# A change to a kernel

A Trainium2 kernel in raw Bass. Each change is traced through the code before it is run; then its result is given, and at the end why.

## The inputs

From the reference program:

~~~python
kernel_name = 'mk_gnn_ffn_d2_gnn_r8_84a425'
~~~

The reference program's inputs, by name, type and shape:

~~~text
x: float32 [12500, 256]
src: int32 [200000]
dst: int32 [200000]
edge_weight: float32 [200000]
L0_gnn_W: float32 [256, 256]
L0_gnn_b: float32 [256]
L0_ffn_gate_w: float32 [256, 8]
L0_ffn_gate_b: float32 [8]
L0_ffn_w1: float32 [8, 256, 1024]
L0_ffn_b1: float32 [8, 1024]
L0_ffn_w2: float32 [8, 1024, 256]
L0_ffn_b2: float32 [8, 256]
L1_gnn_W: float32 [256, 256]
L1_gnn_bias: float32 [256]
L1_gnn_gamma: float32 [256]
L1_gnn_beta: float32 [256]
L1_ffn_W_gat: float32 [256, 16]
L1_ffn_att_src: float32 [4, 4]
L1_ffn_att_dst: float32 [4, 4]
L1_ffn_b_gat: float32 [16]
L1_ffn_ln_gamma: float32 [16]
L1_ffn_ln_beta: float32 [16]
L1_ffn_W1: float32 [4, 256, 512]
L1_ffn_b1: float32 [4, 512]
L1_ffn_W2: float32 [4, 512, 256]
L1_ffn_b2: float32 [4, 256]
L1_ffn_edge_index: int32 [2, 131072]
~~~

## The kernel

This version passes the check below. Parts that the changes do not touch are left out, as marked.

~~~python
import concourse.bass as bass
from concourse import mybir
from contextlib import ExitStack
from collections import namedtuple
F32, I32, BF16, U16 = mybir.dt.float32, mybir.dt.int32, mybir.dt.bfloat16, mybir.dt.uint16
ALU, ACT, AX = mybir.AluOpType, mybir.ActivationFunctionType, mybir.AxisListType
P = 128
N, D = 12500, 256
TILES = -(-N // P)
NPAD = TILES * P
BUCKETS = TILES + 1
GROUP = 7
GROUPS = TILES // GROUP
# ... lines 14 to 17 left out
ECH = -(-(-(-EDGES // P)) // LANES) * LANES
GCH = GEDGES // P
GREC = GCH + TILES
# ... lines 21 to 23 left out
EPAIRS = -(-(-(-EDGES // P) + TILES) // LANES) * LANES
EBLK = -(-EPAIRS // P)
EXPERTS, CAP, HID = 8, -(-5 * N // (4 * 8)), 1024
SLOTS = 2048
GEXP, GHID, HEADS = 4, 512, 4
# ... lines 29 to 40 left out
    def sb(self, name, shape, dt):
        return self.ctx.enter_context(self.nc.sbuf_tensor(f"{name}_{self.nc.next_id()}", shape, dt))
    def ps(self, name, shape, dt=F32):
        return self.ctx.enter_context(self.nc.psum_tensor(f"{name}_{self.nc.next_id()}", shape, dt))
    def sem(self, name):
        s = self.nc.alloc_semaphore(f"{name}_{self.nc.next_id()}")
        self.sems.append(s)
        return s
# ... lines 49 to 57 left out
    def __init__(self, eng, sem, base=0, once=None):
        self.eng, self.sem, self.base, self.n, self.once = eng, sem, base, 0, once
    def __call__(self, *instructions):
        for ins in instructions:
# ... lines 62 to 67 left out
def hold(eng, once, sem, value):
    reg = eng.to_reg(value)
    eng.wait_ge(once, 1)
    eng.wait_ge(sem, reg)
# ... lines 72 to 76 left out
def bc(ap, n, axis=2):
    a = ap.unsqueeze(axis)
    shape = list(a.shape)
    shape[axis] = n
    return a.to_broadcast(shape)
# ... lines 82 to 87 left out
            def link(ins):
                n[0] += 1
                ins.then_inc(done, 1)
                pool.wait_ge(done, n[0])
# ... lines 92 to 105 left out
    xv = x.rearrange("(g j p) d -> g p j d", j=GROUP, p=P)
# ... lines 107 to 110 left out
        xt = [s.sb(f"xt{h}", [P, 2, P], F32) for h in range(2)]
# ... lines 112 to 114 left out
        out_ps = [s.ps(f"out_ps{h}", [P, 512]) for h in range(2)]
        loaded = [s.sem(f"loaded{g}") for g in range(GROUPS)]
        stored = [s.sem(f"stored{h}") for h in range(2)]
        var_done, std_done, normed, chain, turned, copied, multiplied, made, zeros, offset = (s.sem(n) for n in (
            "var_done", "std_done", "normed", "chain", "turned", "copied", "multiplied", "made", "zeros", "offset"))
        rows = lambda g: slice(g * GROUP, (g + 1) * GROUP)
# ... lines 121 to 136 left out
                def moments(g):
                    dve.wait_ge(loaded[g], 16)
                    for j in range(GROUP):
                        link(nc.vector.bn_stats(stats[:, j, :], agg[:, g * GROUP + j, :]))
                        link(nc.vector.bn_aggr(mv[:, g % 2, j, :], stats[:, j, :]))
                    dve.sem_inc(var_done, 1)
# ... lines 143 to 154 left out
            def _(pool):
                for g in range(GROUPS):
                    pool.wait_ge(normed, (g + 1) * GROUP)
                    nc.gpsimd.tensor_tensor(agg[:, rows(g), :], agg[:, rows(g), :], bc(k.b0[:, :], GROUP, 1), ALU.add).then_inc(offset, 1)
            @block.tensor
            def _(pe):
                def turn(t):
                    pe.wait_ge(normed, t + 1)
                    if t >= 2:
                        pe.wait_ge(copied, t - 1)
                    for c in range(2):
                        ins = nc.tensor.transpose(xt_ps[t % 2][:, c, :], f[t // GROUP % 2][:, t % GROUP, c * P:(c + 1) * P], k.ident[:, :])
                    ins.then_inc(turned, 1)
# ... lines 168 to 182 left out
                def turn(t):
                    act.wait_ge(turned, t + 1)
                    if t >= 2:
                        act.wait_ge(multiplied, t - 1)
                    nc.scalar.activation(xt[t % 2][:, :, :], xt_ps[t % 2][:, :, :], ACT.Copy).then_inc(copied, 1)
# ... lines 188 to 202 left out
        B = BUCKETS
# ... lines 204 to 208 left out
        self.first, self.pairs, self.begin, self.rel, self.drel, self.sel = (
            s.sb(n, [P, B], F32) for n in ("first", "pairs", "begin", "rel", "drel", "sel"))
        self.tcol, self.ccol, self.tint = s.sb("tcol", [P, EBLK], F32), s.sb("ccol", [P, EBLK], F32), s.sb("tint", [P, 3 * EBLK + 2], I32)
        self.gcol, self.lcol = s.sb("gcol", [P, 2], F32), s.sb("lcol", [P, 2], F32)
        self.counted, self.summed, self.planned, self.kept = (s.sem(n) for n in ("counted", "summed", "planned", "kept"))
# ... lines 214 to 226 left out
    B, n = BUCKETS, w.parts
# ... lines 228 to 264 left out
        loaded, packed, chain = s.sem("loaded"), s.sem("packed"), s.sem("chain")
# ... lines 266 to 268 left out
            def _(sp):
                sp.dma_start(raw[0:parts, :, :], a["dst"][0:ECH, :].rearrange("(p c) e -> p c e", c=per)).then_inc(loaded, 16)
                sort_loads(sp, e, a["src"][0:ECH, :], a["dst"][0:ECH, :], a["w"][0:ECH, :], packed)
                plan_store(sp, w, plan)
            @block.tensor
            def _(pe):
                plan_sums(nc, pe, k, w)
            @block.vector
            def _(dve):
                link = Chain(dve, chain)
                dve.wait_ge(loaded, 16)
                plan_columns(nc, dve, link, k, w, plan, raw[0:parts, :, :])
                sort_packs(nc, dve, link, k, e, ECH, packed)
E_FREE, G_FREE = 11, 11
# ... lines 283 to 285 left out
    for phase in range(1, free + 8):
# ... lines 287 to 308 left out
        self.chain, self.held, self.turned = s.sem("sort_chain"), s.sem("sort_held"), s.sem("sort_turned")
        self.steps = list(sort_steps(free))
        self.links, self.swaps, self.turns = [0], [0], [0]
# ... lines 312 to 316 left out
    def phase(self, phase):
        return self.steps.index(("flip", phase)) if phase <= self.free + 7 else len(self.steps)
# ... lines 319 to 322 left out
    flat = lambda v: v.rearrange("r e -> (r e)").rearrange("(p n) -> p n", p=P)
    count = high.shape[0]
# ... lines 325 to 353 left out
    link = Chain(dve, w.chain, w.links[first])
# ... lines 355 to 388 left out
def sort_holds(eng, copy, w, first, last):
    for i in range(first, last):
        step, by = w.steps[i]
        if step == "swap":
            if i:
                eng.wait_ge(w.chain, w.links[i])
            pay = w.pay[:, :].rearrange("p (m h d) -> p m h d", h=2, d=by)
            copy(w.spare[:, :].rearrange("p (m d) -> p m d", d=by), pay[:, :, 0, :]).then_inc(w.held, 1)
# ... lines 397 to 401 left out
        src = (key if is_key else w.pay)[:, at]
# ... lines 403 to 409 left out
        self.chain, self.made, self.stored = s.sem("rec_chain"), s.sem("rec_made"), s.sem("rec_stored")
        self.plan, self.columns = plan, Planner(s, self.parts, w.n // P, sums)
def records_on_vector(nc, dve, k, w, r):
    link = Chain(dve, r.chain)
# ... lines 414 to 431 left out
        packed, filled, chain = s.sem("packed"), s.sem("filled"), s.sem("chain")
# ... lines 433 to 435 left out
            def _(sp):
                sort_loads(sp, w, a["gdst"], a["gsrc"], None, packed)
            @block.gpsimd
            def _(pool):
                for v in (high, low):
                    nc.gpsimd.iota(v[:, GCH:GREC], pattern=[[P, TILES]], base=0, channel_multiplier=1).then_inc(filled, 1)
                    nc.gpsimd.memset(v[:, GREC:w.n], NPAD).then_inc(filled, 1)
# ... lines 443 to 464 left out
        turned = [s.ps(f"turned{n}", [P, 3, P]) for n in range(2)]
        gathered, made, transposed, copied, tiles, spare, owned = (s.sem(n) for n in ("gathered", "made", "transposed", "copied", "tiles", "spare", "owned"))
# ... lines 467 to 469 left out
            def _(pool):
                for b in range(nb):
                    for n, r in enumerate(sources.rows):
                        pool.indirect_dma_start(out=got[n][:, b, :], out_offset=None, in_=r,
                                                in_offset=bass.IndirectOffsetOnAxis(ap=plan.chunk[:, b:b + 1], axis=0)).then_inc(gathered, 16)
# ... lines 475 to 508 left out
            def _(pe):
                for b in range(nb):
                    if b >= 2:
                        pe.wait_ge(copied, nf * (b - 1))
                    for f in range(nf):
                        pe.wait_ge(made, nf * b + f + 1)
                        nc.tensor.transpose(turned[b % 2][:, f, :], asf[:, b % 2, f, :], k.ident[:, :]).then_inc(transposed, 1)
def aggregate_edges(nc, k, table, q, agg, begun, w, first, last, clear, tally=None):
    groups = EPAIRS // BANKS
    SPAN = RING * BANKS
    share = lambda g: first + (last - first) * min(g, groups - 2) // (groups - 2)
    with Stage(nc) as s:
        rows = s.sb("rows", [P, SPAN, D], F32)
# ... lines 522 to 524 left out
        if tally:
            COLS = 5
            tallies = -(-GCH // COLS)
            hot, count_ps = s.sb("hot", [P, 2, COLS, 2, P], BF16), s.ps("count_ps", [P, 512])
            hot_done, tallied, worded = s.sem("hot_done"), s.sem("tallied"), s.sem("worded")
            cols = lambda g: range(g * COLS, min((g + 1) * COLS, GCH))
        sort_ps = [part[:, h, :] for h in range(2)]
        gathered = [s.sem(f"gathered{u}") for u in range(SPAN)]
        ready, squared, marked, spread_done, multiplied, added, landed, freed = (s.sem(n) for n in (
            "ready", "squared", "marked", "spread_done", "multiplied", "added", "landed", "freed"))
        cleared = [s.sem(f"cleared{h}") for h in range(2)]
        with nc.Block() as block:
# ... lines 537 to 565 left out
            def _(pool):
                for c in range(ECH):
                    u = c % SPAN
                    if c >= SPAN and u % BANKS == 0:
                        pool.wait_ge(freed, (c - SPAN) // BANKS + 1)
                    pool.indirect_dma_start(out=rows[:, u, :], out_offset=None, in_=table,
                                            in_offset=bass.IndirectOffsetOnAxis(ap=q.row[:, c:c + 1], axis=0)).then_inc(gathered[u], 16)
# ... lines 573 to 649 left out
def turn_weights(nc, k, pairs):
    with Stage(nc) as s:
        nat = s.sb("nat", [P, 2, D], F32)
        turned = [s.ps(f"turned{n}", [P, P]) for n in range(2)]
        loaded, transposed, copied = s.sem("loaded"), s.sem("transposed"), s.sem("copied")
        with nc.Block() as block:
            @block.sync
            def _(sp):
                for n, (w, _) in enumerate(pairs):
                    if n:
                        sp.wait_ge(transposed, 4 * n)
                    sp.dma_start(nat[:, :, :], w.rearrange("(c p) i -> p c i", p=P)).then_inc(loaded, 16)
            @block.tensor
            def _(pe):
                for m in range(4 * len(pairs)):
                    c, i = m % 4 // 2, m % 2
                    pe.wait_ge(loaded, 16 * (m // 4 + 1))
                    if m >= 2:
                        pe.wait_ge(copied, m - 1)
                    nc.tensor.transpose(turned[m % 2][:, :], nat[:, c, i * P:(i + 1) * P], k.ident[:, :]).then_inc(transposed, 1)
            @block.vector
            def _(dve):
                for m in range(4 * len(pairs)):
                    c, i = m % 4 // 2, m % 2
                    dve.wait_ge(transposed, m + 1)
                    nc.vector.tensor_copy(pairs[m // 4][1][:, i, c * P:(c + 1) * P], turned[m % 2][:, :]).then_inc(copied, 1)
def load_small(nc, k, loads):
    with Stage(nc) as s, nc.Block() as block:
        loaded = s.sem("loaded")
        @block.sync
        def _(sp):
# ... lines 681 to 711 stand in the diff
                def moments(g):
                    for j in range(GROUP):
# ... lines 714 to 731 stand in the diff
                    pe.wait_ge(normed, t + 1)
                    if t >= 2:
                        pe.wait_ge(copied, t - 1)
# ... lines 735 to 756 stand in the diff
                        act.wait_ge(multiplied, t - 1)
                    nc.scalar.activation(xt[t % 2][:, :, :], xt_ps[t % 2][:, :, :], ACT.Copy).then_inc(copied, 1)
# ... lines 759 to 772 stand in the diff
    xo, xn, hv = rows(x_old), rows(x_new), rows(h)
    B = 3
    with Stage(nc) as s:
        x = [s.sb(f"x{b}", [P, GROUP, D], F32) for b in range(B)]
        y = [s.sb(f"y{b}", [P, GROUP, D], F32) for b in range(B)]
        f = [s.sb(f"f{b}", [P, GROUP, D], F32) for b in range(2)]
        res = [s.sb(f"res{b}", [P, GROUP, D], F32) for b in range(2)]
        clean = [s.sb(f"clean{b}", [P, GROUP, D], F32) for b in range(2)]
        near, odd = s.sb("near", [P, GROUP, D], F32), s.sb("odd", [P, GROUP, D], U16)
        xt = [s.sb(f"xt{b}", [P, 2, P], F32) for b in range(2)]
        stats, mv = s.sb("stats", [P, GROUP, 6], F32), s.sb("mv", [P, 2, GROUP, 2], F32)
        std, rstd = s.sb("std", [P, 2, GROUP], F32), s.sb("rstd", [P, 2, GROUP], F32)
        xt_ps = [s.ps(f"xt_ps{b}", [P, 2, P]) for b in range(2)]
        out_ps = [s.ps(f"out_ps{b}", [P, 512]) for b in range(2)]
        loaded, fetched, x_stored = ([s.sem(f"{n}{b}") for b in range(B)] for n in ("loaded", "fetched", "x_stored"))
        stored = [s.sem(f"stored{b}") for b in range(2)]
        scaled, cleared, summed, var_done, std_done, normed, chain, turned, copied, multiplied, made = (s.sem(n) for n in (
            "scaled", "cleared", "summed", "var_done", "std_done", "normed", "chain", "turned", "copied", "multiplied", "made"))
        with nc.Block() as block:
            @block.sync
            def _(sp):
                def load(g):
                    if g >= B:
                        sp.wait_ge(normed, (g - B + 1) * GROUP)
                        sp.wait_ge(x_stored[g % B], g // B * 16)
                    sp.dma_start(x[g % B][:, :, :], xo[g, :, :, :]).then_inc(loaded[g % B], 16)
                load(0)
                load(1)
                for g in range(GROUPS):
                    sp.wait_ge(summed, g + 1)
                    sp.dma_start(xn[g, :, :, :], x[g % B][:, :, :]).then_inc(x_stored[g % B], 16)
                    if g + 2 < GROUPS:
                        load(g + 2)
                    if g:
                        sp.wait_ge(made, g * GROUP)
# ... lines 808 to 815 left out
            def _(pool):
                for g in range(GROUPS):
                    if g >= B:
                        pool.wait_ge(summed, g - B + 1)
                    for j in range(GROUP):
                        t = g * GROUP + j
                        pool.indirect_dma_start(out=y[g % B][:, j, :], out_offset=None, in_=table,
                                                in_offset=bass.IndirectOffsetOnAxis(ap=fetch[:, t:t + 1], axis=0)).then_inc(fetched[g % B], 16)
# ... lines 824 to 857 left out
            def _(pe):
                def turn(t):
                    pe.wait_ge(normed, t + 1)
                    if t >= 2:
                        pe.wait_ge(copied, t - 1)
                    for c in range(2):
                        ins = nc.tensor.transpose(xt_ps[t % 2][:, c, :], f[t // GROUP % 2][:, t % GROUP, c * P:(c + 1) * P], k.ident[:, :])
                    ins.then_inc(turned, 1)
                turn(0)
                for t in range(TILES):
                    if t < TILES - 1:
                        turn(t + 1)
                    pe.wait_ge(copied, t + 1)
                    if t >= 2:
                        pe.wait_ge(made, t - 1)
                    for c in range(2):
                        ins = nc.tensor.matmul(out_ps[t % 2][:, 0:D], xt[t % 2][:, c, :], k.w1g[:, c, :], start=c == 0, stop=c == 1)
                    ins.then_inc(multiplied, 1)
            @block.scalar
            def _(act):
                def root(g):
                    act.wait_ge(var_done, g + 1)
                    nc.scalar.activation(std[:, g % 2, :], mv[:, g % 2, :, 1], ACT.Sqrt, bias=k.eps[:, :]).then_inc(std_done, 1)
                def weigh(g):
                    act.wait_ge(fetched[g % B], (g // B + 1) * GROUP * 16)
                    for j in range(GROUP):
                        t = g * GROUP + j
                        nc.scalar.activation(y[g % B][:, j, :], y[g % B][:, j, :], ACT.Copy, scale=scale[:, t:t + 1]).then_inc(scaled, 1)
                def turn(t):
                    act.wait_ge(turned, t + 1)
                    if t >= 2:
                        act.wait_ge(multiplied, t - 1)
                    nc.scalar.activation(xt[t % 2][:, :, :], xt_ps[t % 2][:, :, :], ACT.Copy).then_inc(copied, 1)
# ... lines 891 to 895 left out
                for t in range(TILES):
                    g, j = t // GROUP, t % GROUP
                    if t < TILES - 1:
                        turn(t + 1)
                    if j == 0 and g + 2 < GROUPS:
                        weigh(g + 2)
                    if j == 3 and 2 <= g + 1 < GROUPS:
                        root(g + 1)
                    act.wait_ge(multiplied, t + 1)
# ... lines 905 to 1017 stand in the diff
    places, spent = {}, 0
    for i in range(first, last):
        if w.steps[i][0] == "turn":
            places.setdefault(min(slots - 1, int(spent * FILL / total * slots)), []).append(i)
        spent += cost(*w.steps[i])
    return places
FILL = 0.8
def run_experts(nc, k, xbuf, w1, b1, w2, b2, ybuf, w, first, plan, dest):
    W, FC, BLOCKS = 512, HID // P, SLOTS // 512
    HB = 3
    xv = xbuf.rearrange("(g c p) d -> g p c d", p=P, c=4)
    yv = ybuf.rearrange("(g c p) d -> g p c d", p=P, c=4)
    NB = EXPERTS * BLOCKS
    last = len(w.steps)
    with Stage(nc) as s:
# ... lines 1033 to 1037 left out
        xt = [s.sb(f"xt{n}", [P, 2, W], F32) for n in range(2)]
# ... lines 1039 to 1043 left out
        sort_ps = [s.ps(f"sort_ps{h}", [P, 512])[:, :] for h in range(2)]
        r = Records(s, w, plan, sort_ps[0])
        weights, x_loaded, y_stored = ([s.sem(f"{n}{h}") for h in range(2)] for n in ("weights", "x_loaded", "y_stored"))
        turned, xt_done, hid_mult, hid_done, y_mult, y_done = (s.sem(n) for n in (
# ... lines 1048 to 1144 left out
            def _(dve):
                sort_on_vector(nc, dve, w, first, last, sort_ps)
                records_on_vector(nc, dve, k, w, r)
            @block.gpsimd
            def _(pool):
                sort_holds(pool, nc.gpsimd.tensor_copy, w, first, last)
def normalize_nodes(nc, k, sums, params, x_old, x_new, f_new, w, width, result):
    rows = lambda v: v[0:NPAD, :].rearrange("(g j p) d -> g p j d", j=GROUP, p=P)
    xo, xn, fn = rows(x_old), rows(x_new), rows(f_new)
    group = lambda g: sums[:, g * GROUP:(g + 1) * GROUP, :]
    B, HALVES = 3, GROUPS // 2
# ... lines 1156 to 1158 left out
        last, partial = s.sb("last", [P, P], F32), s.sb("partial", [P, GROUP, D], F32)
# ... lines 1160 to 1163 left out
        xt = [s.sb(f"xt{b}", [P, 2, P], F32) for b in range(2)]
# ... lines 1165 to 1168 left out
        out_ps = [s.ps(f"out_ps{b}", [P, 512]) for b in range(2)]
        loaded, x_stored = ([s.sem(f"{n}{b}") for b in range(B)] for n in ("loaded", "x_stored"))
        f_stored = [s.sem(f"f_stored{b}") for b in range(2)]
# ... lines 1172 to 1227 left out
                def turn(t):
                    pe.wait_ge(normed, t + 1)
                    if t >= 2:
                        pe.wait_ge(copied, t - 1)
                    for c in range(2):
                        ins = nc.tensor.transpose(xt_ps[t % 2][:, c, :], f[t // GROUP % 2][:, t % GROUP, c * P:(c + 1) * P], k.ident[:, :])
                    ins.then_inc(turned, 1)
# ... lines 1235 to 1256 left out
                def turn(t):
                    act.wait_ge(turned, t + 1)
                    if t >= 2:
                        act.wait_ge(multiplied, t - 1)
                    nc.scalar.activation(xt[t % 2][:, :, :], xt_ps[t % 2][:, :, :], ACT.Copy).then_inc(copied, 1)
# ... lines 1262 to 1315 left out
GROWS = HEADS * GEXP + 2 * HEADS
def attention_table(nc, k, a, heads, table, sorted_words, words, src, dst):
    W = HEADS * GEXP
# ... lines 1319 to 1321 left out
        loaded, words_in, chain, made, stored = (s.sem(n) for n in ("loaded", "words_in", "chain", "made", "stored"))
        with nc.Block() as block:
            @block.sync
            def _(sp):
                for r, name in zip(att, ("L1_ffn_att_src", "L1_ffn_att_dst")):
                    sp.dma_start(r[:, :], a[name].rearrange("h e -> (h e)").unsqueeze(0).to_broadcast([P, W])).then_inc(loaded, 16)
                sp.dma_start(words[:, :], sorted_words[0:P * GREC].rearrange("(p n) -> p n", p=P)).then_inc(words_in, 16)
                sp.wait_ge(made, 1)
                sp.dma_start(table.rearrange("(t p) w -> p t w", p=P), mine[:, :, :]).then_inc(stored, 16)
                sp.wait_ge(stored, 16)
# ... lines 1332 to 1344 left out
def attend(nc, k, a, table, words, src, dst, counts, res, nodes, f, ys):
    W, S, B = HEADS * GEXP, HEADS * GEXP + HEADS, GWIDE
# ... lines 1347 to 1350 left out
    fv = f.rearrange("(k q p) d -> k p q d", q=2, p=P)
# ... lines 1352 to 1356 left out
        first, none, has, fix, away, spot = (s.sb(n, [P, 1], F32) for n in ("first", "none", "has", "fix", "away", "spot"))
# ... lines 1358 to 1360 left out
        rows = [s.sb(f"rows{n}", [P, B, GROWS], F32) for n in range(3)]
# ... lines 1362 to 1364 left out
        top = [s.sb(f"top{n}", [P, HEADS, B + 1], F32) for n in range(2)]
        power, value = s.sb("power", [P, 2, HEADS, B + 1], F32), s.sb("value", [P, W, B + 1], F32)
        tail, tails = s.sb("tail", [P, 3, S], F32), s.sb("tails", [S, 3, P + 1], F32)
        best, step = s.sb("best", [S, P + 1], F32), s.sb("step", [S, 2, P + 1], F32)
        joined, open_p = s.sb("joined", [S, P + 1], F32), s.sb("open_p", [S, P + 1], F32)
        row, both, fixed = s.sb("row", [P, GROWS], F32), s.sb("both", [P, 3, S], F32), s.sb("fixed", [P, GROWS], F32)
# ... lines 1371 to 1382 left out
        weights, x_turned, copied, hid_mult, hid_done, y_mult, y_taken = (s.sem(n) for n in (
            "weights", "x_turned", "copied", "hid_mult", "hid_done", "y_mult", "y_taken"))
# ... lines 1385 to 1388 left out
        own, chain, freed, shifted, exped, made, run, based, ended, turned, tail_done, tail_turned, tail_exp, tail_exped, joined_done, carried, row_in, row_exp, row_exped, row_done, row_out, nodes_in = (
            s.sem(n) for n in ("own", "chain", "freed", "shifted", "exped", "made", "run", "based", "ended", "turned", "tail_done", "tail_turned", "tail_exp",
                               "tail_exped", "joined_done", "carried", "row_in", "row_exp", "row_exped", "row_done", "row_out", "nodes_in"))
# ... lines 1392 to 1451 left out
                def turn(k2):
                    pe.wait_ge(x_in[k2 % 3], (k2 // 3 + 1) * 16)
                    if k2:
                        pe.wait_ge(copied, k2)
                    for q in range(2):
                        for d in range(2):
                            ins = nc.tensor.transpose(ft_ps[:, d, q * P:(q + 1) * P], x[k2 % 3][:, q, d * P:(d + 1) * P], k.ident[:, :])
                    ins.then_inc(x_turned, 1)
# ... lines 1460 to 1656 left out
def mix_experts(nc, k, a, total, x, ys, result):
    W, T, E = HEADS * GEXP, TILES, GEXP
    XB, YB, R = 4, 3, 4
    xv, outv = (v.rearrange("(g j p) d -> g p j d", j=GROUP, p=P) for v in (x, result))
    yv = ys.rearrange("(g j p) w -> g p j w", j=GROUP, p=P)
    with Stage(nc) as s:
        v, sq = s.sb("v", [P, T, W], F32), s.sb("sq", [P, T, W], F32)
        rec = s.sb("rec", [P, T, HEADS], F32)
        row = [s.sb(f"row{n}", [P, W], F32) for n in range(3)]
        m1, m2, b, var = (s.sb(n, [P, T], F32) for n in ("m1", "m2", "b", "var"))
        sc, hot1, hot2, pick = (s.sb(n, [P, T, E], F32) for n in ("sc", "hot1", "hot2", "pick"))
        order = s.sb("order", [P, E], F32)
        loaded, chain, var_done, std_done, gap_done, exped = (s.sem(n) for n in (
            "loaded", "chain", "var_done", "std_done", "gap_done", "exped"))
        gate = s.sb("gate", [P, T, E], F32)
        rows = [s.sb(f"rows{n}", [P, GROUP, D], F32) for n in range(XB)]
        made = [s.sb(f"made{n}", [P, GROUP, E * D], F32) for n in range(YB)]
        diag = [s.sb(f"diag{n}", [P, 2, P], F32) for n in range(R)]
        sum_ps = [s.ps(f"sum_ps{n}", [P, 512]) for n in range(R)]
        x_in, y_in, sent = ([s.sem(f"{n}{h}") for h in range(b)] for n, b in (("x_in", XB), ("y_in", YB), ("sent", XB)))
# ... lines 1677 to 1774 left out
    return Pairs(row=s.sb("row", [P, blocks * P], I32), place=s.sb("place", [P, blocks * P], F32),
                           weight=s.sb("weight", [P, blocks * P], F32), tile=s.sb("tile", [P, blocks * P], I32))
def program(nc, a, out, scratch):
    with ExitStack() as ctx:
        k = Kept()
        def const(name, shape, dt):
            return ctx.enter_context(nc.sbuf_tensor(name, shape, dt))
# ... lines 1782 to 1786 left out
        k.before = const("before", [P, P], F32)
        k.qcol_i = const("qcol_i", [P, EBLK], I32)
        k.qcol = const("qcol", [P, EBLK], F32)
        k.zero = const("zero", [P, D], F32)
        k.eps = const("eps", [P, 1], F32)
        constants(nc, k)
        f0 = scratch("f0", [NPAD + P, D], F32)
        def plan(name, pairs, blocks, chunks):
            return Plan(pairs, blocks, chunks, scratch(f"plan_{name}", [(3 * blocks + 2) * P], I32),
                        const(f"chunk_{name}", [P, blocks], I32), const(f"shift_{name}", [P, blocks], F32))
        plans = [plan("a", EPAIRS, EBLK, ECH), plan("e", EPAIRS, EBLK, ECH)]
        sorted_e, words_g = scratch("sorted_e", [ECH * P, 3], F32), scratch("words_g", [P << G_FREE], I32)
        xbuf, ybuf = scratch("xbuf", [EXPERTS * SLOTS, D], F32), scratch("ybuf", [EXPERTS * SLOTS, D], F32)
        by_target = Fields(rows=[a["dst"], a["w"]], fields=[(0, 0, 1), (1, 0, 1)], low=(a["src"], 0, 1))
# ... lines 1801 to 1807 stand in the diff
        k.send = const("send", [P, TILES], I32)
        k.fetch = const("fetch", [P, TILES], I32)
        k.scale = const("scale", [P, TILES], F32)
# ... lines 1811 to 1819 stand in the diff
        with Stage(nc) as s:
            agg = s.sb("agg", [P, BUCKETS, D], F32)
            with Stage(nc) as s2:
                k.w0t, k.b0 = s2.sb("w0t", [P, 2, D], F32), s2.sb("b0", [P, D], F32)
                load_small(nc, k, [(k.b0[:, :], row(a["L0_gnn_b"]).to_broadcast([P, D]))])
                turn_weights(nc, k, [(a["L0_gnn_W"], k.w0t)])
                layer_norm_in(nc, k, a["x"], agg, f0)
            plan_targets(nc, k, a, plans[0], by_src)
            with Stage(nc) as s2:
# ... lines 1829 to 1841 stand in the diff
        update_experts(nc, k, ybuf, k.fetch, k.scale, x1, x2, h1)
        W = HEADS * GEXP
        k.gat_w = const("gat_w", [P, 2, W], F32)
        heads = const("heads", [P, TILES, W], F32)
        load_small(nc, k, [(k.gat_w[:, :, :], halves(a["L1_ffn_W_gat"]))])
        x3, f3 = scratch("x3", [NPAD, D], F32), scratch("f3", [NPAD, D], F32)
        with Stage(nc) as s0:
            counts = s0.sb("counts", [P, P], F32)
            with Stage(nc) as s:
                agg = s.sb("agg1", [P, BUCKETS, D], F32)
                with Stage(nc) as s3:
# ... lines 1853 to 1860 left out
            with Stage(nc) as s:
                table, res = scratch("gat", [NPAD, GROWS], F32), scratch("attended", [(GREC + 1) * P, GROWS], F32)
                words, src, dst = s.sb("words", [P, GREC], I32), s.sb("src", [P, GREC], I32), s.sb("dst", [P, 1], I32)
# ... lines 1864 to 1868 left out
def kernel(**inputs):
# ... lines 1870 to 1872 left out
    def rows(name, n_rows, fill):
        v = np.ascontiguousarray(inputs[name]).reshape(-1)
        full = np.full(n_rows * P, fill, v.dtype)
        full[:v.size] = v
        return full.reshape(n_rows, P)
# ... lines 1878 to 1891 left out
    def scratch(name, shape, dt):
        return nc.dram_tensor(name, shape, dt, kind="Internal").ap()
# ... lines 1894 to 1896 left out
~~~

## The check

Each version is built for the chip and then run in the instruction-level simulator with its race detector on. The run must end, and the outputs must be finite and agree with the reference within bounds. A version can fail by a data race, a semaphore race, a deadlock, NaN or inf, wrong values, a read of memory that it has not written, or a refusal by the build. The simulator fills memory that was never written with NaN and refuses most reads of bytes that still belong to an earlier tile.

## Change 1, to the kernel above

~~~diff
--- before.py
+++ after.py
@@ -681,31 +681,46 @@
             for sbuf, dram in loads:
                 sp.dma_start(sbuf, dram).then_inc(loaded, 16)
             sp.wait_ge(loaded, 16 * len(loads))
-def update_first(nc, k, agg, x1, f1, logits):
+def route_first(nc, k, agg, x1, dest, send, fetch, scale):
     rows = lambda v: v[0:NPAD, :].rearrange("(g j p) d -> g p j d", j=GROUP, p=P)
-    xv, fv = rows(x1), rows(f1)
-    B = 3
+    xv, T, E, G = rows(x1), TILES, EXPERTS, GROUPS
+    B = 5
     with Stage(nc) as s:
         f = [s.sb(f"f{h}", [P, GROUP, D], F32) for h in range(B)]
         xt = [s.sb(f"xt{h}", [P, 2, P], F32) for h in range(2)]
         stats, mv = s.sb("stats", [P, GROUP, 6], F32), s.sb("mv", [P, 2, GROUP, 2], F32)
         std, rstd = s.sb("std", [P, 2, GROUP], F32), s.sb("rstd", [P, 2, GROUP], F32)
+        logits, hot = s.sb("logits", [P, T, E], F32), s.sb("hot", [P, T, E], F32)
+        prob, mark = (s.sb(n, [P, GROUP, E], F32) for n in ("prob", "mark"))
+        past = s.sb("past", [P, T + 1, E], F32)
+        top, sum_p, kept, place = (s.sb(n, [P, GROUP], F32) for n in ("top", "sum_p", "kept", "place"))
+        value, best = s.sb("value", [P, T], F32), s.sb("best", [P, T], F32)
+        order = s.sb("order", [P, E], F32)
         xt_ps = [s.ps(f"xt_ps{h}", [P, 2, P]) for h in range(2)]
         out_ps = [s.ps(f"out_ps{h}", [P, 512]) for h in range(2)]
+        rank_ps = [s.ps(f"rank_ps{h}", [P, 512])[:, 0:GROUP * E] for h in range(2)]
         x_stored = s.sem("x_stored")
-        f_stored = [s.sem(f"f_stored{h}") for h in range(B)]
-        var_done, std_done, normed, chain, turned, copied, multiplied, made = (s.sem(n) for n in (
-            "var_done", "std_done", "normed", "chain", "turned", "copied", "multiplied", "made"))
+        sent = [s.sem(f"sent{h}") for h in range(B)]
+        var_done, std_done, normed, chain, turned, copied, multiplied, made, shifted, exped, hot_done, counted, placed = (s.sem(n) for n in (
+            "var_done", "std_done", "normed", "chain", "turned", "copied", "multiplied", "made", "shifted", "exped", "hot_done", "counted", "placed"))
+        of = lambda g: slice(g * GROUP, (g + 1) * GROUP)
         with nc.Block() as block:
             @block.sync
             def _(sp):
-                for g in range(GROUPS):
-                    sp.dma_start(xv[g, :, :, :], agg[:, g * GROUP:(g + 1) * GROUP, :]).then_inc(x_stored, 16)
-                    sp.wait_ge(normed, (g + 1) * GROUP)
-                    sp.dma_start(fv[g, :, :, :], f[g % B][:, :, :]).then_inc(f_stored[g % B], 16)
-                sp.wait_ge(x_stored, GROUPS * 16)
+                for g in range(G):
+                    sp.dma_start(xv[g, :, :, :], agg[:, of(g), :]).then_inc(x_stored, 16)
+                sp.wait_ge(x_stored, G * 16)
+            @block.gpsimd
+            def _(pool):
+                for g in range(G):
+                    pool.wait_ge(placed, g + 1)
+                    for j in range(GROUP):
+                        t = g * GROUP + j
+                        pool.indirect_dma_start(out=dest, out_offset=bass.IndirectOffsetOnAxis(ap=send[:, t:t + 1], axis=0),
+                                                in_=f[g % B][:, j, :], in_offset=None,
+                                                bounds_check=EXPERTS * SLOTS - 1, oob_is_err=False).then_inc(sent[g % B], 16)
                 for h in range(B):
-                    sp.wait_ge(f_stored[h], len(range(h, GROUPS, B)) * 16)
+                    pool.wait_ge(sent[h], len(range(h, G, B)) * GROUP * 16)
             @block.vector
             def _(dve):
                 link = Chain(dve, chain)
@@ -714,18 +729,64 @@
                         link(nc.vector.bn_stats(stats[:, j, :], agg[:, g * GROUP + j, :]))
                         link(nc.vector.bn_aggr(mv[:, g % 2, j, :], stats[:, j, :]))
                     dve.sem_inc(var_done, 1)
-                moments(0)
-                for g in range(GROUPS):
-                    if g < GROUPS - 1:
-                        moments(g + 1)
+                def norm(g):
                     dve.wait_ge(std_done, g + 1)
                     link(nc.vector.reciprocal(rstd[:, g % 2, :], std[:, g % 2, :]))
                     if g >= B:
                         dve.wait_ge(turned, (g - B + 1) * GROUP)
-                        dve.wait_ge(f_stored[g % B], g // B * 16)
+                        dve.wait_ge(sent[g % B], g // B * GROUP * 16)
                     for j in range(GROUP):
                         nc.vector.tensor_scalar(f[g % B][:, j, :], agg[:, g * GROUP + j, :], mv[:, g % 2, j, 0:1], rstd[:, g % 2, j:j + 1],
                                                 ALU.subtract, ALU.mult).then_inc(normed, 1)
+                def shift(g):
+                    lg = logits[:, of(g), :]
+                    dve.wait_ge(made, (g + 1) * GROUP)
+                    link(nc.vector.tensor_tensor(lg, lg, bc(k.gate_b[:, :], GROUP, 1), ALU.add))
+                    link(nc.vector.tensor_reduce(top[:, :], lg, AX.X, ALU.max))
+                    link(nc.vector.tensor_tensor(lg, lg, bc(top[:, :], E), ALU.subtract))
+                    dve.sem_inc(shifted, 1)
+                def choose(g):
+                    lg, hg, bg = logits[:, of(g), :], hot[:, of(g), :], best[:, of(g)]
+                    dve.wait_ge(exped, g + 1)
+                    link(nc.vector.tensor_reduce(sum_p[:, :], lg, AX.X, ALU.add))
+                    link(nc.vector.reciprocal(sum_p[:, :], sum_p[:, :]))
+                    link(nc.vector.tensor_tensor(prob[:, :, :], lg, bc(sum_p[:, :], E), ALU.mult))
+                    link(nc.vector.tensor_reduce(value[:, of(g)], prob[:, :, :], AX.X, ALU.max))
+                    link(nc.vector.tensor_tensor(mark[:, :, :], prob[:, :, :], bc(value[:, of(g)], E), ALU.is_equal))
+                    link(nc.vector.tensor_tensor(mark[:, :, :], mark[:, :, :], bc(order[:, :], GROUP, 1), ALU.mult))
+                    link(nc.vector.tensor_reduce(bg, mark[:, :, :], AX.X, ALU.max))
+                    link(nc.vector.tensor_tensor(hg, mark[:, :, :], bc(bg, E), ALU.is_equal))
+                    for t in range(g * GROUP, (g + 1) * GROUP):
+                        link(nc.vector.tensor_tensor(past[:, t + 1, :], past[:, t, :], hot[:, t, :], ALU.add))
+                    dve.sem_inc(hot_done, 1)
+                def put(g):
+                    bg = best[:, of(g)]
+                    dve.wait_ge(counted, g + 1)
+                    link(nc.vector.tensor_tensor(prob[:, :, :].rearrange("p t e -> p (t e)"), rank_ps[g % 2],
+                                                 hot[:, of(g), :].rearrange("p t e -> p (t e)"), ALU.mult))
+                    link(nc.vector.tensor_reduce(place[:, :], prob[:, :, :], AX.X, ALU.add))
+                    link(nc.vector.tensor_scalar(kept[:, :], place[:, :], float(CAP), None, ALU.is_lt))
+                    link(nc.vector.tensor_tensor(scale[:, of(g)], value[:, of(g)], kept[:, :], ALU.mult))
+                    link(nc.vector.tensor_scalar(bg, bg, -float(SLOTS), float(E * SLOTS), ALU.mult, ALU.add))
+                    link(nc.vector.scalar_tensor_tensor(fetch[:, of(g)], place[:, :], float(CAP - 1), bg, ALU.min, ALU.add))
+                    link(nc.vector.tensor_scalar(kept[:, :], kept[:, :], -float(E * SLOTS), float(E * SLOTS), ALU.mult, ALU.add))
+                    link(nc.vector.tensor_tensor(place[:, :], place[:, :], bg, ALU.add))
+                    link(nc.vector.tensor_tensor(send[:, of(g)], place[:, :], kept[:, :], ALU.add))
+                    dve.sem_inc(placed, 1)
+                link(nc.vector.tensor_scalar(order[:, :], k.iota[:, 0:E], -1.0, float(E), ALU.mult, ALU.add))
+                link(nc.vector.memset(past[:, 0, :], 0.0))
+                moments(0)
+                for g in range(G + 2):
+                    if g + 1 < G:
+                        moments(g + 1)
+                    if 1 <= g <= G:
+                        shift(g - 1)
+                    if g < G:
+                        norm(g)
+                    if 1 <= g <= G:
+                        choose(g - 1)
+                    if g >= 2:
+                        put(g - 2)
             @block.tensor
             def _(pe):
                 def turn(t):
@@ -735,22 +796,35 @@
                     for c in range(2):
                         ins = nc.tensor.transpose(xt_ps[t % 2][:, c, :], f[t // GROUP % B][:, t % GROUP, c * P:(c + 1) * P], k.ident[:, :])
                     ins.then_inc(turned, 1)
+                def count(g):
+                    pe.wait_ge(hot_done, g + 1)
+                    if g >= 2:
+                        pe.wait_ge(placed, g - 1)
+                    flat = lambda v: v.rearrange("p t e -> p (t e)")
+                    nc.tensor.matmul(rank_ps[g % 2], k.before[:, :], flat(hot[:, of(g), :]), start=True, stop=False)
+                    nc.tensor.matmul(rank_ps[g % 2], k.ones[:, :], flat(past[:, of(g), :]), start=False, stop=True).then_inc(counted, 1)
                 turn(0)
-                for t in range(TILES):
-                    if t < TILES - 1:
+                for t in range(T):
+                    g, j = t // GROUP, t % GROUP
+                    if t < T - 1:
                         turn(t + 1)
+                    if j == 5 and g:
+                        count(g - 1)
                     pe.wait_ge(copied, t + 1)
                     if t >= 2:
                         pe.wait_ge(made, t - 1)
-                    nc.tensor.matmul(out_ps[t % 2][:, 0:EXPERTS], k.ones[0:1, :], k.gate_b[:, :], start=True, stop=False)
                     for c in range(2):
-                        ins = nc.tensor.matmul(out_ps[t % 2][:, 0:EXPERTS], xt[t % 2][:, c, :], k.gate_w[:, c, :], start=False, stop=c == 1)
+                        ins = nc.tensor.matmul(out_ps[t % 2][:, 0:E], xt[t % 2][:, c, :], k.gate_w[:, c, :], start=c == 0, stop=c == 1)
                     ins.then_inc(multiplied, 1)
+                count(G - 1)
             @block.scalar
             def _(act):
                 def root(g):
                     act.wait_ge(var_done, g + 1)
                     nc.scalar.activation(std[:, g % 2, :], mv[:, g % 2, :, 1], ACT.Sqrt, bias=k.eps[:, :]).then_inc(std_done, 1)
+                def power(g):
+                    act.wait_ge(shifted, g + 1)
+                    nc.scalar.activation(logits[:, of(g), :], logits[:, of(g), :], ACT.Exp).then_inc(exped, 1)
                 def turn(t):
                     act.wait_ge(turned, t + 1)
                     if t >= 2:
@@ -759,14 +833,17 @@
                 root(0)
                 root(1)
                 turn(0)
-                for t in range(TILES):
+                for t in range(T):
                     g, j = t // GROUP, t % GROUP
-                    if t < TILES - 1:
+                    if t < T - 1:
                         turn(t + 1)
-                    if j == 3 and 2 <= g + 1 < GROUPS:
+                    if j == 1 and g:
+                        power(g - 1)
+                    if j == 2 and 2 <= g + 1 < G:
                         root(g + 1)
                     act.wait_ge(multiplied, t + 1)
-                    nc.scalar.activation(logits[:, t, :], out_ps[t % 2][:, 0:EXPERTS], ACT.Copy).then_inc(made, 1)
+                    nc.scalar.activation(logits[:, t, :], out_ps[t % 2][:, 0:E], ACT.Copy).then_inc(made, 1)
+                power(G - 1)
 FLT_MAX = 3.4028234663852886e38
 def update_experts(nc, k, table, fetch, scale, x_old, x_new, h):
     rows = lambda v: v[0:NPAD, :].rearrange("(g j p) d -> g p j d", j=GROUP, p=P)
@@ -905,113 +982,6 @@
                     if j == 0 and g >= 2:
                         act.wait_ge(stored[g % 2], g // 2 * 16)
                     nc.scalar.activation(res[g % 2][:, j, :], out_ps[t % 2][:, 0:D], ACT.Copy).then_inc(made, 1)
-def route_tokens(nc, k, logits, send, fetch, scale):
-    T, E = TILES, EXPERTS
-    with Stage(nc) as s:
-        prob, hot, rank, run, tot = (s.sb(n, [P, T, E], F32) for n in ("prob", "hot", "rank", "run", "tot"))
-        top, best, kept, place = (s.sb(n, [P, T], F32) for n in ("top", "best", "kept", "place"))
-        ranks = s.ps("ranks", [P, 2, 512])
-        tots = s.ps("tots", [P, 2, 512])
-        order = s.sb("order", [P, E], F32)
-        chain, shifted, exped, hot_done, counted = (s.sem(n) for n in ("chain", "shifted", "exped", "hot_done", "counted"))
-        half = T // 2 * E
-        with nc.Block() as block:
-            @block.scalar
-            def _(act):
-                act.wait_ge(shifted, 1)
-                nc.scalar.activation(prob[:, :, :], prob[:, :, :], ACT.Exp).then_inc(exped, 1)
-            @block.tensor
-            def _(pe):
-                pe.wait_ge(hot_done, 1)
-                for c in range(2):
-                    rhs = hot[:, c * T // 2:(c + 1) * T // 2, :].rearrange("p t e -> p (t e)")
-                    nc.tensor.matmul(ranks[:, c, 0:half], k.before[:, :], rhs, start=True, stop=True)
-                    nc.tensor.matmul(tots[:, c, 0:half], k.ones[:, :], rhs, start=True, stop=True).then_inc(counted, 1)
-            @block.vector
-            def _(dve):
-                link = Chain(dve, chain)
-                link(nc.vector.tensor_reduce(top[:, :], logits[:, :, :], AX.X, ALU.max))
-                link(nc.vector.tensor_tensor(prob[:, :, :], logits[:, :, :], bc(top[:, :], E), ALU.subtract))
-                dve.sem_inc(shifted, 1)
-                dve.wait_ge(exped, 1)
-                link(nc.vector.tensor_reduce(top[:, :], prob[:, :, :], AX.X, ALU.add))
-                link(nc.vector.reciprocal(top[:, :], top[:, :]))
-                link(nc.vector.tensor_tensor(prob[:, :, :], prob[:, :, :], bc(top[:, :], E), ALU.mult))
-                link(nc.vector.tensor_reduce(top[:, :], prob[:, :, :], AX.X, ALU.max))
-                link(nc.vector.tensor_tensor(hot[:, :, :], prob[:, :, :], bc(top[:, :], E), ALU.is_equal))
-                link(nc.vector.tensor_scalar(order[:, :], k.iota[:, 0:E], -1.0, float(E), ALU.mult, ALU.add))
-                link(nc.vector.tensor_tensor(prob[:, :, :], hot[:, :, :], bc(order[:, :], T, 1), ALU.mult))
-                link(nc.vector.tensor_reduce(best[:, :], prob[:, :, :], AX.X, ALU.max))
-                link(nc.vector.tensor_tensor(hot[:, :, :], prob[:, :, :], bc(best[:, :], E), ALU.is_equal))
-                dve.sem_inc(hot_done, 1)
-                dve.wait_ge(counted, 2)
-                for c in range(2):
-                    sl = slice(c * T // 2, (c + 1) * T // 2)
-                    link(nc.vector.tensor_copy(rank[:, sl, :].rearrange("p t e -> p (t e)"), ranks[:, c, 0:half]))
-                    link(nc.vector.tensor_copy(tot[:, sl, :].rearrange("p t e -> p (t e)"), tots[:, c, 0:half]))
-                for e in range(E):
-                    link(nc.vector.tensor_tensor_scan(run[:, :, e], tot[:, :, e], tot[:, :, e], 0.0, ALU.add, ALU.bypass))
-                link(nc.vector.tensor_tensor(run[:, :, :], run[:, :, :], tot[:, :, :], ALU.subtract))
-                link(nc.vector.tensor_tensor(rank[:, :, :], rank[:, :, :], run[:, :, :], ALU.add))
-                link(nc.vector.tensor_tensor(rank[:, :, :], rank[:, :, :], hot[:, :, :], ALU.mult))
-                link(nc.vector.tensor_reduce(place[:, :], rank[:, :, :], AX.X, ALU.add))
-                link(nc.vector.tensor_scalar(kept[:, :], place[:, :], float(CAP), None, ALU.is_lt))
-                link(nc.vector.tensor_tensor(scale[:, :], top[:, :], kept[:, :], ALU.mult))
-                link(nc.vector.tensor_scalar(best[:, :], best[:, :], -float(SLOTS), float(E * SLOTS), ALU.mult, ALU.add))
-                link(nc.vector.scalar_tensor_tensor(fetch[:, :], place[:, :], float(CAP - 1), best[:, :], ALU.min, ALU.add))
-                link(nc.vector.tensor_scalar(kept[:, :], kept[:, :], -float(E * SLOTS), float(E * SLOTS), ALU.mult, ALU.add))
-                link(nc.vector.tensor_tensor(place[:, :], place[:, :], best[:, :], ALU.add))
-                link(nc.vector.tensor_tensor(send[:, :], place[:, :], kept[:, :], ALU.add))
-def dispatch_tokens(nc, k, f, send, dest, w, first, last):
-    fv = f[0:NPAD, :].rearrange("(g j p) d -> g p j d", j=GROUP, p=P)
-    with Stage(nc) as s:
-        rows = [s.sb(f"rows{h}", [P, GROUP, D], F32) for h in range(2)]
-        idx = s.sb("idx", [P, 2, GROUP], I32)
-        staged, go = s.sem("staged"), s.sem("go")
-        loaded, sent = ([s.sem(f"{n}{h}") for h in range(2)] for n in ("loaded", "sent"))
-        sort_ps = [s.ps(f"sort_ps{h}", [P, 512])[:, :] for h in range(2)]
-        turns = GROUPS // 2
-        with nc.Block() as block:
-            @block.sync
-            def _(sp):
-                def turn(i, again):
-                    for h in range(2):
-                        if again:
-                            hold(sp, go, sent[h], i * 16 * GROUP)
-                        sp.dma_start(rows[h][:, :, :], fv[bass.ds(i * 2 + h, 1), :, :, :].rearrange("o p j d -> (o p) j d")).then_inc(loaded[h], 16)
-                turn(0, False)
-                with sp.Fori(1, turns) as i:
-                    turn(i, True)
-            @block.gpsimd
-            def _(pool):
-                pool.sem_inc(go, 1)
-                def turn(i, again):
-                    for h in range(2):
-                        if again:
-                            hold(pool, go, sent[h], i * 16 * GROUP)
-                        nc.gpsimd.tensor_copy(idx[:, h, :], send[:, bass.ds((i * 2 + h) * GROUP, GROUP)]).then_inc(staged, 1)
-                        hold(pool, go, staged, i * 2 + h + 1)
-                        hold(pool, go, loaded[h], i * 16 + 16)
-                        for j in range(GROUP):
-                            pool.indirect_dma_start(out=dest, out_offset=bass.IndirectOffsetOnAxis(ap=idx[:, h, j:j + 1], axis=0),
-                                                    in_=rows[h][:, j, :], in_offset=None,
-                                                    bounds_check=EXPERTS * SLOTS - 1, oob_is_err=False).then_inc(sent[h], 16)
-                turn(0, False)
-                with pool.Fori(1, turns) as i:
-                    turn(i, True)
-                for h in range(2):
-                    pool.wait_ge(sent[h], turns * 16 * GROUP)
-            @block.vector
-            def _(dve):
-                sort_on_vector(nc, dve, w, first, last, sort_ps)
-            @block.scalar
-            def _(act):
-                sort_holds(act, lambda out, src: nc.scalar.activation(out, src, ACT.Copy), w, first, last)
-            @block.tensor
-            def _(pe):
-                for i in range(first, last):
-                    if w.steps[i][0] == "turn":
-                        sort_turn(nc, pe, k, w, i, sort_ps)
 def turn_places(w, first, last, slots):
     cost = lambda step, by: {"flip": 1, "turn": 9, "swap": 7}[step]
     total = sum(cost(*w.steps[i]) for i in range(first, last))
@@ -1801,7 +1771,7 @@
         sorted_c = sorted_e.rearrange("(c e) f -> c (e f)", e=P)
         by_source = Fields(rows=[sorted_c], fields=[(0, 1, 3), (0, 2, 3)], low=(sorted_c, 0, 3))
         k.gate_w = const("gate_w", [P, 2, EXPERTS], F32)
-        k.gate_b = const("gate_b", [1, EXPERTS], F32)
+        k.gate_b = const("gate_b", [P, EXPERTS], F32)
         k.w1g = const("w1g", [P, 2, D], F32)
         k.big = const("big", [P, 1], F32)
         k.small = const("small", [P, 1], F32)
@@ -1811,9 +1781,8 @@
         row = lambda v: v.unsqueeze(0)
         halves = lambda v: v.rearrange("(c p) o -> p c o", p=P)
         load_small(nc, k, [(k.gate_w[:, :, :], halves(a["L0_ffn_gate_w"])),
-                           (k.gate_b[:, :], row(a["L0_ffn_gate_b"])), (k.w1g[:, :, :], halves(a["L1_gnn_W"]))])
+                           (k.gate_b[:, :], row(a["L0_ffn_gate_b"]).to_broadcast([P, EXPERTS])), (k.w1g[:, :, :], halves(a["L1_gnn_W"]))])
         x1, x2 = scratch("x1", [NPAD, D], F32), scratch("x2", [NPAD, D], F32)
-        f1 = scratch("f1", [NPAD, D], F32)
         sorting = Stage(nc)
         sorting.__enter__()
         by_src = Sorter(sorting, E_FREE, True)
@@ -1829,13 +1798,9 @@
                 q = pair_buffers(s2, EBLK)
                 pair_arrays(nc, k, plans[0], q, by_target, True)
                 aggregate_edges(nc, k, f0, q, agg, True, by_src, 0, by_src.phase(E_FREE + 1), [(xbuf, D)])
-            with Stage(nc) as s2:
-                logits = s2.sb("logits", [P, TILES, EXPERTS], F32)
-                update_first(nc, k, agg, x1, f1, logits)
-                route_tokens(nc, k, logits, k.send, k.fetch, k.scale)
-        dispatch_tokens(nc, k, f1, k.send, xbuf, by_src, by_src.phase(E_FREE + 1), by_src.phase(E_FREE + 2))
+            route_first(nc, k, agg, x1, xbuf, k.send, k.fetch, k.scale)
         run_experts(nc, k, xbuf, a["L0_ffn_w1"], a["L0_ffn_b1"], a["L0_ffn_w2"], a["L0_ffn_b2"], ybuf,
-                    by_src, by_src.phase(E_FREE + 2), plans[1], sorted_e)
+                    by_src, by_src.phase(E_FREE + 1), plans[1], sorted_e)
         sorting.__exit__(None, None, None)
         h1 = scratch("h1", [NPAD + P, D], F32)
         load_small(nc, k, [(h1[NPAD:NPAD + P, :], k.zero[:, 0:D])])
~~~

### Trace

1. The diff, hunk by hunk.
 - `update_first` becomes `route_first`. `B` goes from 3 to 5 `f` buffers. It adds `logits`, `hot`, `past`, `prob`, `mark`, small columns, two `rank_ps` tensors, and the semaphores `sent[h]`, `shifted`, `exped`, `hot_done`, `counted`, `placed`.
 - Sync now only stores `x1`. Pool scatters `f` rows straight into `dest` through `send`.
 - Vector gains `norm`, `shift`, `choose`, `put`, and a loop of `G + 2` trips.
 - Tensor gains `count(g)` and loses the bias matmul. Scalar gains `power(g)`, and `root` moves from `j == 3` to `j == 2`.
 - `route_tokens` and `dispatch_tokens` go.
 - `gate_b` grows to `[P, EXPERTS]`, loaded by broadcast. `f1` goes, and `run_experts` starts its sort at `phase(E_FREE + 1)`.

2. Constants. `TILES` = ceil(12500/128) = 98, `GROUPS` = 14, `G` = 14, `CAP` = ceil(62500/32) = 1954. Group 0 is tiles 0 to 6 and group 1 is tiles 7 to 13.

3. Store and scatter. Does Pool read `f[g % B]` before it is normalised? It waits `placed >= g + 1`, which Vector raises after `put(g)`, and that follows `norm(g)` and all the linked writes of `send`. The buffer is reused in `norm(g)` for g >= 5 after `sent[g % B]` reaches `g // B * 112`. For g = 5 that is 112, seven scatters at 16 each, so the full count of the first use is required. The wait on `turned` at `(g - 4) * 7` covers Tensor's reads. Reuse is guarded.

4. `rank_ps`. Each is 512 fp32, one 2 KiB bank, of which 56 columns are used. The first matmul has `start=True`, the second `start=False`, to the same columns, so the second accumulates. Reuse at g >= 2 waits `placed >= g - 1`, meaning `put(g - 2)` has finished reading that parity. `past[:, of(g), :]` covers rows 7g to 7g+6, all written by the time `hot_done` is g + 1.

5. Vector's order, by hand.
 - Before the loop: `order`, `past[:, 0]`, `moments(0)`.
 - Trip g = 0: `moments(1)`, then `norm(0)`, which waits `std_done >= 1` and ends with `normed` = 7. `shift`, `choose` and `put` are skipped.
 - Trip g = 1: `moments(2)`, then `shift(0)`, then `norm(1)`, then `choose(0)`.
 - `shift(0)` opens with `dve.wait_ge(made, (g + 1) * GROUP)`, so it waits for `made >= 7`. `norm(1)`, the only source of `normed` above 7, stands behind that wait in the same in-order instruction stream.

6. Who raises `made` to 7? Only Scalar, one per tile: `nc.scalar.activation(logits[:, t, :], out_ps[t % 2][:, 0:E], ACT.Copy).then_inc(made, 1)`. The seventh increment is tile t = 6.

7. Scalar up to t = 6. It runs `root(0)`, `root(1)`, `turn(0)`; `root(1)` needs `var_done` = 2, which trip g = 0 gives through `moments(1)`. Tiles 0 to 5 then proceed, each first calling `turn(t + 1)`, reaching `turn(6)` at t = 5. At t = 6 the order is `turn(7)`, then `act.wait_ge(multiplied, 7)`, then the copy that brings `made` to 7. `turn(7)` opens with `act.wait_ge(turned, t + 1)`, that is `turned >= 8`.

8. Tensor up to t = 6. Its loop also runs `turn(t + 1)` before the matmuls of tile t. At t = 6 it calls `turn(7)`, whose first line is `pe.wait_ge(normed, t + 1)`, that is `normed >= 8`. The matmul of tile 6, which would bring `multiplied` to 7, is behind it.
 `count` does not come earlier for group 0, because `if j == 5 and g` is false at g = 0. Hence at t = 6 Tensor holds at `normed >= 8` with `multiplied` = 6.

9. Is there any other source of `normed` = 8? The increment stands only in the `tensor_scalar` of `norm`, seven per group. After `norm(0)` the value is 7. The eighth comes from `norm(1)`, behind `shift(0)`.
 The cycle is therefore closed:
 - Vector at `made >= 7`, holding 6.
 - Scalar at `turned >= 8`, holding 7.
 - Tensor at `normed >= 8`, holding 7.

 Each value is exactly one short, on every schedule.

10. Could the look-ahead be absorbed by a queue running past a wait? The Trainium skill gives TensorE a reorder window only for pulling weight loads ahead of in-flight matmuls; the matmuls themselves stay in program order. It describes the Vector and Scalar queues as strict FIFO. Neither rule lets `norm(1)` pass `shift(0)`, or the matmul of tile 6 pass the transpose of tile 7.

11. Comparison with the removed loop. The old Vector body ran `moments(g + 1)` and then the normalisation, waiting on `std_done`, and for reused buffers on `turned` and `f_stored`. It had no wait on `made`, so the one-tile look-ahead of both `turn` calls was harmless. The inserted `shift(g - 1)` before `norm(g)` creates the dependence on the last tile of the previous group, which cannot finish before the first tile of the next is turned.

12. Remaining places. `power(g - 1)` at `j == 1` of group g needs `shifted >= g`; `shift(g - 1)` needs tiles through 7g - 1, which by Scalar's place are done, so it adds no cycle of its own. `root(g + 1)` at `j == 2` needs `moments(g + 1)`, first in trip g, behind trip g - 1, whose waits concern older tiles.
 `gate_b` is loaded across P partitions before its Vector read. `send` and `fetch` keep the integer outputs the removed code had. The total SBUF sum cannot be formed, because the sorter and constants are partly left out.

13. Weighing. The look-ahead cycle is certain and is met at tile 6 of the first group, before any scatter or count. No certain build refusal on operands appears in the printed lines. The forecast is a deadlock: Vector at `made`, Scalar at `turned`, Tensor at `normed`, with Pool stuck at `placed >= 1`.

Verdict before the run: it deadlocks (chance of passing: 3 in 100).

### Result

The version deadlocked.

~~~text
DeadlockException: Deadlock detected!
simulate(): machine quiescent with 8 timeline(s) still parked — deadlock:
  Core 0: PE waits for DVE, DVE waits for ACT, ACT waits for PE.
  Core 0: PE is stuck at I-59750 (EventSemaphore, just before kernel.py:797): normed_57945 (Sem111) is 7 and must be >= 8. DVE I-58403 (TensorScalarPtr, kernel.py:739) would add 1, but comes 5 instructions after I-58393, where DVE is stuck; 90 more instructions would add to it.
  Core 0: DVE is stuck at I-58393 (TensorTensor, kernel.py:744): made_57950 (Sem116) is 6 and must be >= 7. ACT I-60576 (Activation, kernel.py:845) would add 1, but comes 2 instructions after I-60573, where ACT is stuck; 91 more instructions would add to it.
  Core 0: ACT is stuck at I-60573 (EventSemaphore, just before kernel.py:832): turned_57947 (Sem113) is 7 and must be >= 8. PE I-59752 (Matmult, kernel.py:797) would add 1, but comes 2 instructions after I-59750, where PE is stuck; 90 more instructions would add to it.
  Core 0: SP is stuck at I-61093 (EventSemaphore, just after kernel.py:711): barrier_Pool_Activation_PE_DVE_SP_release (Sem97) is 0 and must be >= 1. PL I-61096 (EventSemaphore, just before kernel.py:54) would add 4, but comes 201 instructions after I-57978, where PL is stuck; 30 more instructions would add to it.
  Core 0: PL is stuck at I-57978 (RegisterMove, just before kernel.py:719): placed_57955 (Sem121) is 0 and must be >= 1. DVE I-58540 (EventSemaphore, just before kernel.py:7
~~~

## Trying a fix

Step 9 of the trace found this cycle. The message confirms it: `made` 6 of 7 stops DVE, `turned` 7 of 8 stops ACT, and `normed` 7 of 8 stops PE. A repair can issue `norm(g)` before `shift(g - 1)`, keeping both look-ahead turns.

~~~diff
--- before.py
+++ after.py
@@ -780,8 +780,8 @@
                     if g + 1 < G:
                         moments(g + 1)
+                    if g < G:
+                        norm(g)
                     if 1 <= g <= G:
                         shift(g - 1)
-                    if g < G:
-                        norm(g)
                     if 1 <= g <= G:
                         choose(g - 1)
~~~

With `norm(g)` first, `normed` reaches (g + 1) * 7 before Vector waits for `made` at g * 7, so `turn(7)` and its successors can run. `norm(g)` needs `root(g)`, at j == 2 of group g - 1, behind `power(g - 2)`, whose `shift` lies in an earlier trip. Buffer reuse needs `put(g - 5)`, in trip g - 3. The remaining risk is in the left-out lines of `run_experts`, which now takes more sort steps. Chance of passing: 86 in 100.

The patched version passed the check.

The run confirms that swapping the two calls cures the fault and that the rest of the change holds in the simulator; the patched version was not run on a chip. By the printed waits, moving both look-ahead turns behind the last tile of a group would also mend it; that was not run. "`norm(g)` needs `root(g)`, at j == 2" holds from g = 2; `root(0)` and `root(1)` stand before Scalar's loop.

## Why change 1 failed

The fault lies in the code's order of waits: an engine takes its waits in program order, so nothing that a wait needs, directly or through other engines, may stand behind it in the same stream.

The removed `update_first` had the same look-ahead in both calls of `turn(t + 1)`, but its Vector loop never waited on `made`.

A chip would hang too: the semaphores can never reach their values, and the Trainium skill's debugging page lists an unsatisfiable set of waits as a usual cause of a kernel hang.

The trace in hindsight. Steps 5 to 9 decided it, and they hold. The simulator's result agrees with step 10, that no reordering escapes the ring, and confirms step 13's Pool stuck at `placed` 0. Step 12 leaves the SBUF total open because lines are left out; the version got as far as simulation, so the build did not refuse it. The pass of the patched version bears out step 12 in that `power` and `root` close no cycle of their own.

To carry over. When a wait on a later pipeline stage is inserted into the engine that feeds the first stage, check whether a one-tile look-ahead downstream makes the last tile of a group need the next group's input, and whether that input is issued behind the new wait.
